# A change to a kernel

A Trainium2 kernel in raw Bass. Each change is traced through the code before it is run; then its result is given, and at the end why.

## The inputs

From the reference program:

~~~python
kernel_name = 'mk_macaron_d1_jaxref_r4_7d5bcb'
_drawn_inputs = setup_inputs
def setup_inputs(seed: int=0):
    np.random.seed(seed)
    _w = jnp.asarray
    def _L0_attn_setup():
        import jax, jax.numpy as jnp
        import numpy as np
        LOCAL_RADIUS = 127
        TOKENS_PER_BLOCK = 16
        NEG = -1000000000.0
        def _concat_3_blocks(x):
            p = jnp.pad(x, [(0, 0), (1, 1), (0, 0), (0, 0), (0, 0)])
            return jnp.concatenate([p[:, :-2], p[:, 1:-1], p[:, 2:]], axis=2)
        def _softmax_with_extra_logit(x, axis=-1):
            m = jnp.maximum(jax.lax.stop_gradient(x.max(axis, keepdims=True)), 0)
            unnorm = jnp.exp(x - m)
            denom = unnorm.sum(axis, keepdims=True) + jnp.exp(-m)
            return unnorm / denom
        key = jax.random.key(seed)
        ks = jax.random.split(key, 5)
        B, L, D, H, dh = (2, 1024, 256, 16, 64)
        return {'x': jax.random.normal(ks[0], (B, L, D), jnp.float32), 'Wq': jax.random.normal(ks[1], (D, H, dh), jnp.float32) * 0.02, 'Wk': jax.random.normal(ks[2], (D, H, dh), jnp.float32) * 0.02, 'Wv': jax.random.normal(ks[3], (D, H, dh), jnp.float32) * 0.02, 'Wo': jax.random.normal(ks[4], (H, dh, D), jnp.float32) * 0.02}
    _L0_attn_in = _L0_attn_setup()
    def _L0_ffn_setup():
        import jax, jax.numpy as jnp
        import numpy as np
        EPS = 1e-08
        def _ternary_linear(x, w):
            alpha = jnp.mean(jnp.abs(w))
            w_t = jnp.sign(w) * (jnp.abs(w) > 0.5 * alpha).astype(w.dtype)
            w_q = w + jax.lax.stop_gradient(w_t - w)
            d = x.shape[-1]
            rms = jnp.sqrt(jnp.sum(x * x, axis=-1, keepdims=True)) / jnp.sqrt(jnp.asarray(d, x.dtype))
            x_norm = x / (rms + EPS)
            return jnp.einsum('bsd,fd->bsf', x_norm, w_q)
        key = jax.random.key(seed)
        k1, k2, k3 = jax.random.split(key, 3)
        d_model, d_ff = (256, 1024)
        B, S = (4, 1024)
        x = jax.random.normal(k1, (B, S, d_model), dtype=jnp.float32)
        w_up = jax.random.normal(k2, (d_ff, d_model), dtype=jnp.float32) * 0.02
        w_down = jax.random.normal(k3, (d_model, d_ff), dtype=jnp.float32) * 0.02
        return {'x': x, 'w_up': w_up, 'w_down': w_down}
    _L0_ffn_in = _L0_ffn_setup()
    _d = {'L0_attn_x': _L0_attn_in['x'], 'L0_attn_Wq': _L0_attn_in['Wq'], 'L0_attn_Wk': _L0_attn_in['Wk'], 'L0_attn_Wv': _L0_attn_in['Wv'], 'L0_attn_Wo': _L0_attn_in['Wo'], 'L0_ffn_w_up': _L0_ffn_in['w_up'], 'L0_ffn_w_down': _L0_ffn_in['w_down']}
    _x0 = _d['L0_attn_x']
    _d['L0_attn_x'] = jax.random.normal(jax.random.fold_in(jax.random.key(seed), 1), (4, 2048, 256), dtype=_x0.dtype)
    del _x0
    return _d
def setup_inputs(seed=0):
    import zlib
    import numpy as np
    out = dict(_drawn_inputs(seed))
    spreads = {}
    factors = {'L0_attn_Wq': 2.959, 'L0_attn_Wk': 3.139}
    for name, (base, spread) in spreads.items():
        noise = np.random.default_rng([zlib.crc32(name.encode()), seed]).standard_normal(out[name].shape)
        drawn = base * np.exp(spread * noise) if base else spread * noise
        out[name] = jnp.asarray(drawn.astype(out[name].dtype))
    for name, factor in factors.items():
        out[name] = (out[name] * factor).astype(out[name].dtype)
    return out
~~~

## The kernel

This version passes the check below. Parts that the changes do not touch are left out, as marked.

~~~python
import concourse.bass as bass
import numpy as np
from concourse import mybir
from contextlib import ExitStack
F32 = mybir.dt.float32
# ... lines 6 to 11 stand in the diff
AX_XY = mybir.AxisListType.XY
RMAX = bass.bass_isa.ReduceOp.max
RADD = bass.bass_isa.ReduceOp.add
P = 128
D = 256
KD = D // P
FF = 1024
NF = FF // P
H, DH = 16, 64
HD = H * DH
NPAIR = H // 2
BATCH, SEQ = 4, 2048
NBLK = BATCH * SEQ // P
BLK_PER_BATCH = SEQ // P
TB = 4
TOK = TB * P
NTILE = NBLK // TB
GROUP = 16
GPB = P // GROUP
LN_EPS = 1e-5
RMS_EPS = 1e-8
# ... lines 33 to 38 stand in the diff
        def sb(name, shape, dt):
            return ctx.enter_context(nc.sbuf_tensor(name, shape, dt))
        self.x = sb("x_resident", [P, FRONT + NBLK + BEHIND, D], F32)
        self.w_up = sb("w_up_ternary_T", [P, KD, FF], F16)
        self.w_down = sb("w_down_ternary_T", [P, NF, D], F16)
# ... lines 44 to 50 stand in the diff
        self.qk_scale = sb("qk_scale", [P, 1], F32)
        self.neg_qk_scale = sb("neg_qk_scale", [P, 1], F32)
        self.vo_scale = sb("vo_scale", [P, 1], F32)
    def block(self, n):
        return self.x[:, FRONT + n, :] if isinstance(n, int) else self.x[:, bass.ds(n + FRONT, 1), :].rearrange("p a d -> p (a d)")
def prepare(nc, w, x_in, wq, wk, wv, wo, w_up, w_down):
    with ExitStack() as ctx:
        def sb(name, shape, dt):
            return ctx.enter_context(nc.sbuf_tensor(name, shape, dt))
        def sem(name):
            return ctx.enter_context(nc.semaphore(name))
# ... lines 62 to 64 left out
        tern_up = sb("tern_up", [P, NF, D], F16)
        tern_down = sb("tern_down", [P, KD, FF], F16)
        positive = sb("positive", [P, NF * D], F16)
# ... lines 68 to 75 left out
        turned = [ctx.enter_context(nc.psum_tensor(f"turned{i}", [P, 4, P], F16)) for i in range(2)]
        up_loaded, down_loaded, raw_loaded = sem("up_loaded"), sem("down_loaded"), [sem(f"raw_{n}_loaded") for n in "qkvo"]
        x_loaded = sem("first_x_loaded")
        pool_step, consts_ready = sem("pool_step"), sem("consts_ready")
# ... lines 80 to 100 left out
        def _(pool):
            for t in (w.ident32, w.ident16, w.mask):
                nc.gpsimd.memset(t[:], 0.0).then_inc(pool_step, 1)
            nc.gpsimd.memset(w.group16[:], 1.0).then_inc(pool_step, 1)
            pool.wait_ge(pool_step, 4)
            for t in (w.ident32, w.ident16):
                nc.gpsimd.affine_select(out=t[:], in_=t[:], compare_op=ALU.not_equal, fill=1.0, base=0,
                                        pattern=[[-1, P]], channel_multiplier=1).then_inc(consts_ready, 1)
            nc.gpsimd.affine_select(out=w.group16[:], in_=w.group16[:], compare_op=ALU.is_ge, fill=0.0,
                                    base=0, pattern=[[-GROUP, GPB]], channel_multiplier=1).then_inc(pool_step, 1)
            pool.wait_ge(pool_step, 5)
# ... lines 112 to 122 stand in the diff
            nc.gpsimd.partition_all_reduce(wmax_all[:], wmax[:], P, RMAX).then_inc(wmax_everywhere, 1)
        @block.vector
        def _(dve):
            steps = [0]
            def step(ins):
                steps[0] += 1
                ins.then_inc(dve_step, 1)
# ... lines 130 to 144 left out
            for n, (src, dst) in enumerate(((raw_up, tern_up), (raw_down, tern_down))):
# ... lines 146 to 148 left out
                nc.vector.scalar_tensor_tensor(out=flat_out, in0=flat_in, scalar=thr[:, n:n + 1], in1=positive[:],
                                               op0=ALU.is_gt, op1=ALU.subtract).then_inc(tern_ready, 1)
# ... lines 151 to 161 left out
            step(nc.vector.scalar_tensor_tensor(out=w.qk_scale[:], in0=pow2[:, 0:1], scalar=DH ** -0.5,
                                                in1=pow2[:, 1:2], op0=ALU.mult, op1=ALU.mult))
            nc.vector.tensor_scalar(w.neg_qk_scale[:], w.qk_scale[:], -1.0, None, ALU.mult)
            nc.vector.tensor_tensor(w.vo_scale[:], pow2[:, 2:3], pow2[:, 3:4], ALU.mult)
            for n, dst in enumerate([*w.wqkv, w.wo]):
                flat = dst[:].rearrange("p s a b -> p s (a b)")
                dve.wait_ge(high_ready, n + 1)
                nc.vector.scalar_tensor_tensor(out=flat[:, LO], in0=raw[n][:], scalar=inv2[:, n:n + 1],
# ... lines 170 to 176 stand in the diff
                    pe.wait_ge(turn_copied, n - 1)
                for j in range(4):
                    m = (4 * n + j) % 16
                    if n < 4:
                        k, f = divmod(m, NF)
                        src = tern_up[:, f, k * P:(k + 1) * P]
                    else:
                        f, k = divmod(m, KD)
                        src = tern_down[:, k, f * P:(f + 1) * P]
                    last = nc.tensor.transpose(turned[n % 2][:, j, :], src, w.ident16[:])
                last.then_inc(turn_done, 1)
        @block.scalar
        def _(act):
            up = w.w_up[:].rearrange("p k f -> p (k f)")
            down = w.w_down[:].rearrange("p f d -> p (f d)")
            for n in range(8):
                act.wait_ge(turn_done, n + 1)
                dst = (up if n < 4 else down)[:, (n % 4) * 512:(n % 4 + 1) * 512]
                nc.scalar.activation(dst, turned[n % 2][:].rearrange("p a b -> p (a b)"),
                                     ACT.Copy).then_inc(turn_copied, 1)
            act.wait_ge(inv2_ready, 1)
            for n, dst in enumerate([*w.wqkv, w.wo]):
                nc.scalar.activation(dst[:, HI].rearrange("p a b -> p (a b)"), raw[n][:], ACT.Copy,
                                     scale=inv2[:, n:n + 1]).then_inc(high_ready, 1)
def ffn_phase(nc, w, x_in=None, out=None):
    first = x_in is not None
    tag = "a" if first else "c"
    with ExitStack() as ctx:
        def sb(name, shape, dt):
            return ctx.enter_context(nc.sbuf_tensor(f"{name}_{tag}", shape, dt))
        def psum(name, shape, dt=F32):
            return ctx.enter_context(nc.psum_tensor(f"{name}_{tag}", shape, dt))
        def sem(name):
            return ctx.enter_context(nc.semaphore(f"{name}_{tag}"))
# ... lines 211 to 219 left out
        xt = [[sb(f"xT{s}{b}", [P, KD, TOK], F16) for b in range(2)] for s in "hl"]
        h = sb("h", [P, NF, TOK], F32)
        hs = [[sb(f"h{s}{b}", [P, NF, TOK], F16) for b in range(2)] for s in "hl"]
# ... lines 223 to 235 left out
        xn2s = [sb(f"x_normed2{s}", [P, TB, D], F16) for s in "hl"]
# ... lines 237 to 245 left out
        turned, xhi_ready, xlo_ready = sem("turned"), sem("xhi_ready"), sem("xlo_ready")
# ... lines 247 to 253 left out
        def separate(eng):
            eng.sem_inc(passed, 1)
        block = ctx.enter_context(nc.Block())
        def tiles(eng, step):
            step(0, 0)
            step(1, 1)
            with eng.Fori(1, NTILE // 2 - 1) as pair:
                step(pair * 2, 0)
                step(pair * 2 + 1, 1)
            for t in range(NTILE - 2, NTILE + (2 if first else 1)):
                step(t, t % 2)
# ... lines 265 to 267 left out
        def _(sp):
            if first:
                src = x_in.rearrange("b (n p) d -> p (b n) d", p=P)
                def load(t, b):
                    if not known(t) or t >= PRELOADED + 2:
                        sp.wait_ge(x_loaded[b], (t - b) * 8 - 16)
                        separate(sp)
# ... lines 275 to 282 left out
            if out is not None:
                dst = out.rearrange("b (n p) d -> p (b n) d", p=P)
                with sp.Fori(0, NTILE) as t:
                    sp.wait_ge(y_added, t * TB + TB)
                    separate(sp)
# ... lines 288 to 291 left out
        def _(pool):
# ... lines 293 to 299 left out
            def h_lo(t, b, c):
# ... lines 301 to 303 left out
                f = slice(2 * c, 2 * c + 2)
                nc.gpsimd.tensor_tensor(hs[LO][b][:, f], h[:, f], hs[HI][b][:, f],
                                        ALU.subtract).then_inc(hlo_ready, 1)
            def step(t, b):
                busy = not known(t) or t < NTILE
                earlier = first and (not known(t) or t >= 2)
                if known(t) and t == 0:
                    if first:
                        pool.sem_inc(xn2lo_ready, 1)
# ... lines 313 to 324 left out
                if earlier:
                    pool.wait_ge(xn2hi_ready, t - 1)
                    pool.wait_ge(g_done, t - 1)
                    nc.gpsimd.tensor_tensor(xn2s[LO][:], xn2[:], xn2s[HI][:], ALU.subtract).then_inc(xn2lo_ready, 1)
# ... lines 329 to 331 left out
            tiles(pool, step)
        @block.vector
        def _(dve):
            count = {"base": 0, "n": 0}
            def step_of(ins):
                count["n"] += 1
                ins.then_inc(dve_step, 1)
                dve.wait_ge(dve_step, count["base"] + count["n"])
            def normalise_begin(t, b):
                if first and (not known(t) or t >= PRELOADED):
                    dve.wait_ge(x_loaded[b], (t - b) * 8)
                    separate(dve)
# ... lines 344 to 346 left out
                separate(dve)
# ... lines 348 to 354 left out
            def normalise_end(t):
# ... lines 356 to 360 left out
                if not known(t) or t >= 1:
                    dve.wait_ge(turned, t * 2)
# ... lines 363 to 365 left out
            def x_lo(t, b):
                for k in range(KD):
                    dve.wait_ge(xhi_ready, t * 2 + k + 1)
                    nc.vector.tensor_tensor(xt[LO][b][:, k], xT_ps[:, k], xt[HI][b][:, k],
# ... lines 370 to 394 left out
            def second_begin(t):
                dve.wait_ge(y_added, t * TB + TB)
                separate(dve)
# ... lines 398 to 400 left out
                separate(dve)
# ... lines 402 to 411 left out
            def g_split(t):
                dve.wait_ge(g_done, t + 2)
                at = (slice(t * TB * GPB, (t + 1) * TB * GPB) if known(t) else bass.ds(t * (TB * GPB), TB * GPB))
                step_of(nc.vector.tensor_copy(w.g[:, :, HI, at], g_ps[:]))
                nc.vector.tensor_tensor(w.g[:, :, LO, at], g_ps[:], w.g[:, :, HI, at],
                                        ALU.subtract).then_inc(g_copied, 1)
            def step(t, b):
# ... lines 419 to 422 left out
                if known(t) and t == 0:
                    if first:
                        dve.sem_inc(g_copied, 1)
# ... lines 426 to 457 left out
            with dve.Fori(1, NTILE // 2 - 1) as pair:
                count["base"], count["n"] = (pair - 1) * per_round + before, 0
# ... lines 460 to 462 left out
            count["base"], count["n"] = before + per_round * (NTILE // 2 - 2), 0
# ... lines 464 to 466 left out
        def _(pe):
            def turn(t):
                for k in range(KD):
# ... lines 470 to 475 left out
                    last.then_inc(turned, 1)
            def up(t, b, pair):
                if pair == 0:
                    pe.wait_ge(xlo_ready, t * 2 + 2)
                for f in (2 * pair, 2 * pair + 1):
# ... lines 481 to 483 left out
                    for k in range(KD):
                        for s in (HI, LO):
# ... lines 486 to 496 left out
            def down(t, b, c):
# ... lines 498 to 500 left out
                for f in range(NF):
                    if c == 0 and f % 2 == 0:
                        pe.wait_ge(hlo_ready, t * 4 + f // 2 + 1)
                    for s in (HI, LO):
# ... lines 505 to 508 left out
            def side(t):
                pe.wait_ge(xn2lo_ready, t + 2)
                pe.wait_ge(g_copied, t + 1)
                for k in range(KD):
                    for c in range(TB):
                        for s in (HI, LO):
                            last = nc.tensor.matmul(g_ps[:, k, c * GPB:(c + 1) * GPB],
                                                    xn2s[s][:, c, k * P:(k + 1) * P], w.group16[:],
                                                    start=(s == HI), stop=(s == LO))
                last.then_inc(g_done, 1)
            def step(t, b):
                if known(t) and t == 0:
                    if first:
                        pe.sem_inc(g_done, 1)
# ... lines 523 to 535 left out
            tiles(pe, step)
        @block.scalar
        def _(act):
            def x_hi(t, b):
                for k in range(KD):
                    act.wait_ge(turned, t * 2 + k + 1)
                    if not known(t) or t >= 2:
                        act.wait_ge(up_done, (t - 1) * NF)
                    nc.scalar.activation(xt[HI][b][:, k], xT_ps[:, k], ACT.Copy).then_inc(xhi_ready, 1)
            def hidden(t, b, pair):
# ... lines 546 to 550 left out
                both = slice(2 * pair, 2 * pair + 2)
# ... lines 552 to 554 left out
                nc.scalar.activation(hs[HI][b][:, both], h[:, both], ACT.Copy).then_inc(hhi_ready, 1)
# ... lines 556 to 558 left out
            def step(t, b):
                if known(t) and t == 0:
                    x_hi(0, 0)
                for pair in range(4):
# ... lines 563 to 566 left out
                    if pair == 1 and first and (not known(t) or t >= 2):
                        act.wait_ge(xn2_ready, (t - 1) * TB)
                        act.wait_ge(g_done, t - 1)
                        nc.scalar.activation(xn2s[HI][:], xn2[:], ACT.Copy).then_inc(xn2hi_ready, 1)
            tiles(act, step)
def attention_phase(nc, w):
    V1, Q0, XTR, Q1, K0, YT1, K1, OUTP, YT0, V0 = PLAIN = range(10)
    SK0, SK1, SV0, SV1 = range(10, 14)
    FIRST_ORDER = [SK1, V1, Q0, XTR, Q1, SV1, K0, YT1, K1, OUTP, YT0, V0]
    LAST_ORDER = [V1, Q0, XTR, Q1, K0, YT1, K1, OUTP, SK0, YT0, V0, SV0]
# ... lines 577 to 581 left out
    LAST_SIDE = {13: SK0, 15: SV0}
    TURNS = (XTR, YT1, YT0)
    KEYS, QUERIES, VALUES = (K0, K1, SK0, SK1), (Q0, Q1), (V0, V1, SV0, SV1)
    SECOND = (K1, Q1, V1, SK1, SV1, YT1)
    N_PIECES = {k: 1 if k in TURNS else 4 if k == OUTP else 2 for k in range(14)}
    NI = len(PLAIN)
    RING = 4
    SIDE = RING
    U = RING * H
# ... lines 591 to 597 stand in the diff
    PRE_ITEMS = len(PRE)
    PRE_KEYS = sum(kind in KEYS for kind in PRE_ORDER)
    with ExitStack() as ctx:
        def sb(name, shape, dt):
            return ctx.enter_context(nc.sbuf_tensor(name, shape, dt))
        def psum(name, shape, dt=F32):
            return ctx.enter_context(nc.psum_tensor(name, shape, dt))
        def sem(name):
            return ctx.enter_context(nc.semaphore(name))
        stats = sb("b_stats", [P, 6], F32)
        mv = sb("b_mean_var", [P, 2], F32)
        var_eps = sb("b_var_eps", [P, 1], F32)
        minus_half = sb("b_minus_half", [P, 1], F32)
        rstd = sb("b_rstd", [P, 1], F32)
        xn = sb("b_x_normed", [P, D], F32)
        xt = [sb(f"b_xT{n}", [P, KD, 2, P], F16) for n in range(2)]
        staged = sb("staged", [P, 2, HD], F16)
# ... lines 615 to 622 stand in the diff
        extra = sb("extra_logit", [P, 2, H], F32)
        denom = sb("denominator", [P, H // 2], F32)
        rden = sb("inv_denominator", [P, H // 2], F32)
        y = [sb(f"y{n}", [P, HD // 2], F32) for n in range(2)]
        yt = sb("yT_parts", [P, 2, NPAIR, P], F16)
        score_ps = [psum(f"score_ps{n}", [P, 4 * P]) for n in range(2)]
        turn_ps = [psum(f"turn_ps{n}", [P, 4 * P]) for n in range(2)]
        y_ps = [psum(f"y_ps{n}", [P, HD // 2]) for n in range(2)]
        item_ps = [psum(f"item_ps{n}", [P, 4 * P]) for n in range(2)]
        class Events:
            def __init__(self, name, ahead=0):
                self.sem, self.ahead = sem(name), ahead
            def wait(self, eng, n):
# ... lines 636 to 646 stand in the diff
        item_done = sem("item_done")
        hi_done = sem("hi_done")
        lo_done = sem("lo_done")
        var_done, rstd_done, xn_done = sem("b_var_done"), sem("b_rstd_done"), sem("b_xn_done")
        k_copied, q_copied = sem("k_copied"), sem("q_copied")
        dve_step, cleared, half_set = sem("b_dve_step"), sem("b_cleared"), sem("half_set")
        y_cleared = sem("y_cleared")
        passed = sem("b_passed")
        block = ctx.enter_context(nc.Block())
        def separate(eng):
            eng.sem_inc(passed, 1)
        class At:
            def __init__(self, b, i):
                self.first, self.last = (isinstance(i, int) and i == 0), (isinstance(i, int) and i == ROUNDS - 1)
                self.round = b * ROUNDS + i
                self.heads = self.round * U
                self.halves = self.round * (2 * RING)
                self.blocks = self.round * RING
                sides = b * 4 + (0 if self.first else 2)
                self.items = self.round * (NI * RING) + (sides + PRE_ITEMS)
                self.his = self.round * ((NI - 1) * RING) + (sides + PRE_ITEMS)
                self.keys = self.round * (2 * RING) + (b * 2 + (PRE_KEYS if self.first else PRE_KEYS + 1))
                self.orders = [PLAIN] * RING
                if self.first:
                    self.orders = [FIRST_ORDER] + [PLAIN] * (RING - 1)
                if self.last:
                    self.orders = [PLAIN] * (RING - 1) + [LAST_ORDER]
# ... lines 674 to 686 left out
            def place(self, j, kind):
# ... lines 688 to 695 left out
        class End(At):
            def __init__(self):
                self.first = self.last = False
                self.heads, self.halves, self.blocks = NBLK * H, NBLK * 2, NBLK
                self.items = PRE_ITEMS + 4 * BATCH + NI * NBLK
                self.his = PRE_ITEMS + 4 * BATCH + (NI - 1) * NBLK
# ... lines 702 to 706 left out
        def side_item(at, j, h):
            if at.first and j == 0:
                return FIRST_SIDE.get(h)
            if at.last and j == RING - 1:
                return LAST_SIDE.get(h)
# ... lines 712 to 715 left out
        def due(at, u):
            j, h = divmod(u, H)
            if u == 0:
                return [] if at.first else [(-1, k) for _, k in finished(at, -1, H - 1)]
            return finished(at, j, h - 1) if h else finished(at, j - 1, H - 1)
        def due_late(at, u):
            return finished(at, RING - 1, H - 1) if at.last and u == U - 1 else []
        def batches(eng, body):
            with eng.Fori(0, BATCH) as b:
                body(At(b, 0), b)
# ... lines 726 to 744 stand in the diff
        def _(sp):
            def copy_keys(slot, c):
                cols = slice(512 * c, 512 * c + 512)
                for parity in range(2):
                    for part in range(2):
                        rows, to = slice(64 * parity, 64 * parity + 64), slice(64 * part, 64 * part + 64)
                        sp.dma_start(kr[to, slot, :, parity, cols], staged[rows, :, cols]).then_inc(k_copied, 16)
            def copy_queries(which, c):
                cols = slice(512 * c, 512 * c + 512)
                for parity in range(2):
                    for part in range(2):
                        rows, to = slice(64 * parity, 64 * parity + 64), slice(64 * part, 64 * part + 64)
                        sp.dma_start(qs[to, which, parity, cols], staged[rows, part, cols]).then_inc(q_copied, 16)
            keys = queries = 0
            for index, (kind, n) in enumerate(PRE):
                if kind in KEYS:
# ... lines 761 to 763 left out
                    copy_keys(SIDE if kind == SK0 else n, int(kind in SECOND))
# ... lines 765 to 771 left out
            def keys_item(at, j, kind, slot, copied):
                sp.wait_ge(lo_done, at.item(j, kind) + 1)
                separate(sp)
                sp.wait_ge(k_copied, copied * DUPS)
                separate(sp)
                copy_keys(slot, int(kind in SECOND))
            def body(at, b):
                for j in range(RING):
                    scores_done.wait(sp, at.heads + H * j - 1)
                    separate(sp)
                    copied = at.keys_before(j)
                    for kind in at.orders[j]:
                        if kind in QUERIES:
                            c = int(kind in SECOND)
                            sp.wait_ge(lo_done, at.item(j, kind) + 1)
                            separate(sp)
                            sp.wait_ge(q_copied, ((at.blocks + j + 1) * 2 + c) * DUPS)
                            separate(sp)
                            copy_queries((j + 1) % 2, c)
                        elif kind in (K0, K1):
                            keys_item(at, j, kind, (j + 2) % RING, copied)
                            copied = copied + 1
                        elif kind in (SK0, SK1):
                            if kind == SK0:
                                scores_done.wait(sp, at.heads + H * j + H // 2 - 1)
                                separate(sp)
                            keys_item(at, j, kind, SIDE, copied)
# ... lines 799 to 803 left out
        def _(pool):
            nc.gpsimd.memset(minus_half[:], -0.5).then_inc(half_set, 1)
            pool.wait_ge(half_set, 1)
            def inverse_deviation(n):
                pool.wait_ge(var_done, n + 1)
                nc.gpsimd.tensor_tensor(rstd[:], var_eps[:], minus_half[:], ALU.pow).then_inc(rstd_done, 1)
            def body(at, b):
                for u in range(U):
                    j, h = divmod(u, H)
# ... lines 813 to 829 stand in the diff
                for k in tiles:
                    for m, (a, b) in enumerate(((HI, HI), (HI, LO), (LO, HI))):
                        last = nc.tensor.matmul(out, left(k, a), right(k, b), start=(k == 0 and m == 0),
                                                stop=(k == n - 1 and m == 2))
                return last
            def bank_free(index, gap):
                pe.wait_ge(lo_done, index - (gap - 1))
            def project(kind, bank, source, pieces=(0, 1)):
                c = int(kind in SECOND)
                if kind not in VALUES:
                    wt = w.wqkv[1 if kind in KEYS else 0]
                    for r in range(4):
                        if r // 2 in pieces:
                            cols = slice((4 * c + r) * P, (4 * c + r + 1) * P)
                            last = parts(bank[:, r * P:(r + 1) * P], lambda k, s: wt[:, s, k, cols], source, range(KD), KD)
                else:
                    cols = slice(512 * c, 512 * c + 512)
                    last = parts(bank[:], source, lambda k, s: w.wqkv[2][:, s, k, cols], pieces, KD)
# ... lines 848 to 854 left out
            def turn_y(h, e):
                bank = y_ps[h]
                y_done.wait(pe, e)
# ... lines 858 to 870 left out
            def scores(at, u):
                j, h = divmod(u, H)
                pair, parity = divmod(h, 2)
                max_done.wait(pe, at.heads + u - 2)
                if h == 0:
                    pe.wait_ge(k_copied, at.keys_before(j) * DUPS)
                    pe.wait_ge(q_copied, (at.blocks + j + 1) * 2 * DUPS)
                if h == H // 2 and at.first and j == 0:
                    pe.wait_ge(k_copied, (at.keys_before(j) + 1) * DUPS)
# ... lines 880 to 889 stand in the diff
                        last = nc.tensor.matmul(out[:, t * P:(t + n) * P], q, kr[:, slot:slot + n, part, parity, cols],
                                                start=not started, stop=(not todo and part == LO),
                                                skip_group_check=True)
                        started = True
# ... lines 894 to 900 stand in the diff
            def values(at, v):
                j, h = divmod(v, H)
                if h == 0:
                    pe.wait_ge(lo_done, at.item(j, V1) + 1)
                if h == H // 2:
# ... lines 906 to 915 stand in the diff
                return lambda k, s: w.g[:, k, s, bass.ts(b, P)]
            def block_item(at, b, j, kind, pieces):
                index = at.item(j, kind)
                bank, gap = at.place(j, kind)
                if kind == XTR:
                    y_done.wait(pe, at.halves + 2 * j - 1)
                    turn_x(bank, at.blocks + j + 2)
# ... lines 923 to 934 left out
                elif kind in (SK0, SV0):
# ... lines 936 to 942 left out
            for index, (kind, n) in enumerate(PRE):
# ... lines 944 to 950 left out
                project(kind, pre_bank(index), side_source(0) if kind in (SK0, SV0) else block_source(n))
            def body(at, b):
                for u in range(U):
                    j, h = divmod(u, H)
                    turn_probs(at, u - TURN_LAG)
# ... lines 956 to 960 left out
                        if kind not in TURNS:
                            block_item(at, b, j, kind, (piece,))
                    if h == XTR_SLOT:
                        block_item(at, b, j, XTR, (0,))
                    if side in (SK0, SV0, SV1):
                        block_item(at, b, j, side, (0, 1))
                    values(at, u - PV_LAG)
# ... lines 968 to 974 stand in the diff
            pe.sem_inc(scores_done.sem, 1)
            batches(pe, body)
            end = End()
            turn_probs(end, -2)
            values(end, -3)
            turn_probs(end, -1)
            values(end, -2)
            values(end, -1)
            turn_y(1, end.halves - 1)
            pe.wait_ge(lo_done, end.items)
            project_out(item_ps[0], end.items)
        def destination(kind, part, xt_parity, slot):
# ... lines 987 to 991 left out
            if kind in VALUES:
                return vr[:, slot, part, 512 * c:512 * c + 512]
# ... lines 994 to 998 left out
        def ring_slot(j, kind):
            return SIDE if kind in (SK0, SK1, SV0, SV1) else (j + (1 if kind == V1 else 2)) % RING
        @block.scalar
        def _(act):
            def high(kind, index, bank, xt_parity, slot, waits=()):
                act.wait_ge(item_done, index + 1)
                for s, n in waits:
                    act.wait_ge(s, n)
                dst, src = destination(kind, HI, xt_parity, slot), result(kind, bank)
                nc.scalar.activation(dst, src, ACT.Copy).then_inc(hi_done, 1)
# ... lines 1009 to 1021 stand in the diff
                    return
                copied = at.keys_before(j) if j >= 0 else 0
                starts = at.first and j == 0
                waits = []
                if kind == Q0:
                    waits = [(k_copied, (copied if starts else copied - 1) * DUPS)]
                if kind == SK1:
# ... lines 1029 to 1031 left out
                if kind in (K0, K1):
                    waits = [(q_copied, ((at.blocks + j + 1) * 2 + 1 + (kind == K1)) * DUPS)]
                if kind == SK0:
                    waits = [(k_copied, (copied + 1) * DUPS)]
                if kind == V0:
                    waits = [(pv_done.sem, at.heads + H * j + pv_done.ahead)]
                if kind == SV0:
                    waits = [(pv_done.sem, at.heads + (H * j + H // 2) + pv_done.ahead)]
# ... lines 1040 to 1066 stand in the diff
        def _(dve):
            count = {"base": 0, "n": 0}
            def step(ins):
                count["n"] += 1
                ins.then_inc(dve_step, 1)
                dve.wait_ge(dve_step, count["base"] + count["n"])
            def low(kind, hi_index, bank, xt_parity, slot):
                dve.wait_ge(hi_done, hi_index + 1)
                dst, hi = (destination(kind, part, xt_parity, slot) for part in (LO, HI))
                src = result(kind, bank)
# ... lines 1077 to 1083 stand in the diff
                dve.wait_ge(item_done, index + 1)
                nc.vector.scalar_tensor_tensor(out=w.block(n), in0=bank[:, 0:D], scalar=w.vo_scale[:],
                                               in1=w.block(n), op0=ALU.mult, op1=ALU.add).then_inc(lo_done, 1)
            def statistics(n):
                step(nc.vector.bn_stats(stats[:], w.block(n)))
                separate(dve)
                step(nc.vector.bn_aggr(mv[:], stats[:]))
                nc.vector.tensor_scalar(var_eps[:], mv[:, 1:2], LN_EPS, None, ALU.add).then_inc(var_done, 1)
# ... lines 1092 to 1097 left out
            def normalise_y(at, v, items_before):
                j, h = divmod(v, H)
                eight = slice(h - 7, h + 1)
                extra_done.wait(dve, at.halves + 2 * j + half(v))
                step(nc.vector.tensor_tensor(denom[:], sums[:, j % 2, eight], extra[:, j % 2, eight], ALU.add))
                step(nc.vector.reciprocal(rden[:], denom[:]))
                pv_done.wait(dve, at.heads + v)
                dve.wait_ge(item_done, items_before)
                nc.vector.tensor_tensor(y[half(v)][:].rearrange("p (h e) -> p h e", h=8),
                                        y_ps[half(v)][:].rearrange("p (h e) -> p h e", h=8),
                                        rden[:].unsqueeze(2).broadcast_to([P, 8, DH]),
# ... lines 1109 to 1112 left out
            for index, (kind, n) in enumerate(PRE):
                low(kind, index, pre_bank(index), n % 2, SIDE if kind == SV0 else n)
# ... lines 1115 to 1117 left out
            def item(at, j, kind):
                if kind == OUTP:
                    add_out(at.item(j, kind), at.blocks + j - 1, at.place(j, kind)[0])
                else:
                    low(kind, at.hi(j, kind), at.place(j, kind)[0], j % 2, ring_slot(j, kind))
            before = count["n"]
            PER_ROUND = RING * (2 + 2 * 2)
            def body(at, b):
# ... lines 1126 to 1141 stand in the diff
                    if h == NORM_SLOT:
                        normalise_x(at.blocks + j + 3, at.item(j, XTR) + 1)
                    if h in (3, 11):
                        normalise_y(at, u - 4, at.before(j))
# ... lines 1146 to 1152 stand in the diff
            batches(dve, body)
            end = End()
            count["base"], count["n"] = before + PER_ROUND * BATCH * ROUNDS, 0
            turned_low(end, -2)
            turned_low(end, -1)
            normalise_y(end, -1, end.items)
            low(YT1, end.his, y_ps[1], 0, 0)
            add_out(end.items + 1, NBLK - 1, item_ps[0])
# ... lines 1161 to 1183 left out
~~~

## The check

Each version is built for the chip and then run in the instruction-level simulator with its race detector on. The run must end, and the outputs must be finite and agree with the reference within bounds. A version can fail by a data race, a semaphore race, a deadlock, NaN or inf, wrong values, a read of memory that it has not written, or a refusal by the build. The simulator fills memory that was never written with NaN and refuses most reads of bytes that still belong to an earlier tile.

## Change 1, to the kernel above

~~~diff
--- before.py
+++ after.py
@@ -6,6 +6,7 @@
 F16 = mybir.dt.float16
 BF16 = mybir.dt.bfloat16
 I32 = mybir.dt.int32
+U16 = mybir.dt.uint16
 ALU = mybir.AluOpType
 ACT = mybir.ActivationFunctionType
 AX_X = mybir.AxisListType.X
@@ -33,6 +34,7 @@
 NEG = -1.0e30
 FRONT, BEHIND = 1, 3
 HI, LO = 0, 1
+INNER, FIRST, LAST = 0, 1, 2
 PRELOADED = 2
 class Persistent:
     def __init__(self, nc, ctx):
@@ -44,7 +46,7 @@
         self.wqkv = [sb(f"w{n}_split", [P, 2, KD, HD], F16) for n in "qkv"]
         self.wo = sb("wo_split", [P, 2, NPAIR, D], F16)
         self.g = sb("side_sums_T", [P, KD, 2, (BATCH + 1) * P], F16)
-        self.mask = sb("mask", [P, 4 * P], BF16)
+        self.mask = sb("mask", [P, 3, 3 * P], BF16)
         self.ident32 = sb("ident32", [P, P], F32)
         self.ident16 = sb("ident16", [P, P], F16)
         self.group16 = sb("group_one_hot", [P, GPB], F16)
@@ -112,11 +114,10 @@
             nc.gpsimd.affine_select(out=w.group16[:], in_=w.group16[:], compare_op=ALU.is_ge, fill=0.0,
                                     base=GROUP - 1, pattern=[[GROUP, GPB]],
                                     channel_multiplier=-1).then_inc(consts_ready, 1)
-            left, right = w.mask[:, 0:P], w.mask[:, 3 * P:4 * P]
-            nc.gpsimd.affine_select(out=left, in_=left, compare_op=ALU.is_gt, fill=NEG,
-                                    base=0, pattern=[[1, P]], channel_multiplier=-1).then_inc(consts_ready, 1)
-            nc.gpsimd.affine_select(out=right, in_=right, compare_op=ALU.is_gt, fill=NEG,
-                                    base=0, pattern=[[-1, P]], channel_multiplier=1).then_inc(consts_ready, 1)
+            for place, compare, sign in ((INNER, ALU.not_equal, 1), (FIRST, ALU.is_gt, 1), (LAST, ALU.is_gt, -1)):
+                outer = w.mask[:, place, 0:P]
+                nc.gpsimd.affine_select(out=outer, in_=outer, compare_op=compare, fill=NEG, base=0,
+                                        pattern=[[-sign, P]], channel_multiplier=sign).then_inc(consts_ready, 1)
             pool.wait_ge(absum_ready, 2)
             nc.gpsimd.partition_all_reduce(absum_all[:], absum[:], P, RADD).then_inc(absum_everywhere, 1)
             pool.wait_ge(wmax_ready, 4)
@@ -170,7 +171,7 @@
                                                in1=flat[:, HI], op0=ALU.mult, op1=ALU.subtract)
         @block.tensor
         def _(pe):
-            pe.wait_ge(consts_ready, 5)
+            pe.wait_ge(consts_ready, 6)
             for n in range(8):
                 pe.wait_ge(tern_ready, 1 + n // 4)
                 if n >= 2:
@@ -591,7 +592,7 @@
     ROUNDS = BLK_PER_BATCH // RING
     DUPS = 4 * 16
     STATS_SLOT, NORM_SLOT = 12, 13
-    TURN_LAG, PV_LAG = 2, 3
+    EXP_LAG, TURN_LAG, PV_LAG = 1, 2, 3
     PRE = [(XTR, 0), (K0, 0), (K1, 0), (XTR, 1), (V0, 0), (V1, 0), (K0, 1), (K1, 1), (V0, 1), (Q0, 0), (Q1, 0),
            (SV0, 0), (SK0, 0)]
     PRE_ORDER = [kind for kind, _ in PRE]
@@ -615,8 +616,8 @@
         qs = sb("q_stacked", [P, 2, 2, HD], F16)
         kr = sb("k_twice", [P, RING + 1, 2, 2, HD], F16)
         vr = sb("v_parts", [P, RING + 1, 2, HD], F16)
-        probs = [sb(f"probs{n}", [P, 4 * P], F32) for n in range(2)]
-        pt = [sb(f"probsT{n}", [P, 2, 4 * P], F16) for n in range(2)]
+        probs = [sb(f"probs{n}", [P, 3 * P], F32) for n in range(2)]
+        pt = [sb(f"probsT{n}", [P, 2, 5 * P], F16) for n in range(2)]
         score_max = sb("score_max", [P, 2, H], F32)
         bias = sb("exp_bias", [P, 2, H], F32)
         sums = sb("prob_sums", [P, 2, H], F32)
@@ -636,11 +637,13 @@
                 eng.wait_ge(self.sem, n + 1 + self.ahead)
         scores_done = Events("scores_done", 1)
         max_done = Events("max_done", 2)
-        bias_done = Events("bias_done")
+        bias_done = Events("bias_done", 1)
         exp_done = Events("exp_done", 2)
         turned = Events("b_turned", TURN_LAG)
         pthi_done = Events("pthi_done", TURN_LAG)
         ptlo_done = Events("ptlo_done", TURN_LAG + 2)
+        merged = Events("merged")
+        parted = Events("parted", TURN_LAG + 1)
         pv_done = Events("pv_done", PV_LAG + 2)
         extra_done = Events("extra_done", 1)
         y_done = Events("y_done", 2)
@@ -726,19 +729,27 @@
                 with eng.Fori(1, ROUNDS - 1) as i:
                     body(At(b, i), b)
                 body(At(b, ROUNDS - 1), b)
-        LEFT, MIDDLE, OWN, RIGHT = range(4)
-        def tiles(at, v):
+        OUTER, MIDDLE, OWN, LEFT, RIGHT = range(5)
+        BEYOND = 3
+        merged_cols = slice(0, 3 * P)
+        def place_of(at, v):
             j = v // H
             if at.first and j == 0:
-                return range(MIDDLE, RIGHT + 1)
+                return FIRST
             if (at.last and j == RING - 1) or (at.first and j < 0) or isinstance(at, End):
-                return range(LEFT, OWN + 1)
-            return range(LEFT, RIGHT + 1)
-        def columns(at, v):
-            t = tiles(at, v)
-            return slice(t[0] * P, (t[-1] + 1) * P)
-        def slot_of_tile(j, t):
-            return {LEFT: (j - 1) % RING, MIDDLE: SIDE, OWN: j % RING, RIGHT: (j + 1) % RING}[t]
+                return LAST
+            return INNER
+        def score_tiles(at, v):
+            j, place = v // H, place_of(at, v)
+            left, right = (j - 1) % RING, (j + 1) % RING
+            tiles = [(OUTER, right if place == FIRST else left), (MIDDLE, SIDE), (OWN, j % RING)]
+            return tiles + ([(BEYOND, right)] if place == INNER else [])
+        def value_tiles(at, v):
+            j, place = v // H, place_of(at, v)
+            left, right = (j - 1) % RING, (j + 1) % RING
+            inner = [(MIDDLE, SIDE), (OWN, j % RING)]
+            return inner + ([(LEFT, left), (RIGHT, right)] if place == INNER
+                            else [(OUTER, right if place == FIRST else left)])
         def half(v):
             return (v % H) // (H // 2)
         @block.sync
@@ -813,17 +824,36 @@
                     max_done.wait(pool, at.heads + u)
                     nc.gpsimd.tensor_tensor(bias[:, j % 2, h:h + 1], score_max[:, j % 2, h:h + 1],
                                             w.neg_qk_scale[:], ALU.mult).then_inc(bias_done.sem, 1)
+                    part_outer(at, u - TURN_LAG)
                     if h == STATS_SLOT:
                         inverse_deviation(at.blocks + j + 3)
+            def part_outer(at, v):
+                ptlo_done.wait(pool, at.heads + v)
+                pv_done.wait(pool, at.heads + v - 2)
+                if place_of(at, v) != INNER:
+                    parted.wait(pool, at.heads + v - 1)
+                    pool.sem_inc(parted.sem, 1)
+                    return
+                separate(pool)
+                for t, sign in ((LEFT, 1), (RIGHT, -1)):
+                    last = nc.gpsimd.affine_select(out=pt[v % 2][:, :, t * P:(t + 1) * P], in_=pt[v % 2][:, :, 0:P],
+                                                   compare_op=ALU.is_gt, fill=0.0, base=0,
+                                                   pattern=[[0, 2], [-sign, P]], channel_multiplier=sign)
+                last.then_inc(parted.sem, 1)
+            pool.sem_inc(parted.sem, 1)
+            pool.sem_inc(bias_done.sem, 1)
             inverse_deviation(0)
             nc.gpsimd.memset(vr[:, 2:], 0.0).then_inc(cleared, 1)
             inverse_deviation(1)
             for t in (*probs, *pt, yt):
                 nc.gpsimd.memset(t[:], 0.0).then_inc(cleared, 1)
             nc.gpsimd.memset(sums[:], 1.0).then_inc(cleared, 1)
+            nc.gpsimd.memset(bias[:], 0.0).then_inc(cleared, 1)
             nc.gpsimd.memset(extra[:], 1.0).then_inc(cleared, 1)
             inverse_deviation(2)
             batches(pool, body)
+            part_outer(End(), -2)
+            part_outer(End(), -1)
         @block.tensor
         def _(pe):
             def parts(out, left, right, tiles, n):
@@ -880,10 +910,10 @@
                 out = score_ps[u % 2]
                 cols = slice(pair * P, (pair + 1) * P)
                 q = qs[:, j % 2, parity, cols]
-                todo, started = list(tiles(at, u)), False
+                todo, started = score_tiles(at, u), False
                 while todo:
-                    t, slot, n = todo[0], slot_of_tile(j, todo[0]), 1
-                    while n < len(todo) and slot_of_tile(j, todo[n]) == slot + n:
+                    (t, slot), n = todo[0], 1
+                    while n < len(todo) and todo[n][1] == slot + n:
                         n += 1
                     todo = todo[n:]
                     for part in (HI, LO):
@@ -894,7 +924,7 @@
                 last.then_inc(scores_done.sem, 1)
             def turn_probs(at, v):
                 exp_done.wait(pe, at.heads + v)
-                for t in tiles(at, v):
+                for t in (OUTER, MIDDLE, OWN):
                     last = nc.tensor.transpose(turn_ps[v % 2][:, t * P:(t + 1) * P],
                                                probs[v % 2][:, t * P:(t + 1) * P], w.ident32[:])
                 last.then_inc(turned.sem, 1)
@@ -906,10 +936,12 @@
                     pe.wait_ge(lo_done, at.item(j, YT1) + 1)
                 ptlo_done.wait(pe, at.heads + v)
                 out = y_ps[half(v)][:, (h % 8) * DH:(h % 8 + 1) * DH]
-                passes = [(t, a, b) for t in tiles(at, v) for a, b in ((HI, HI), (HI, LO), (LO, HI))]
-                for n, (t, a, b) in enumerate(passes):
+                passes = [(t, slot, a, b) for t, slot in value_tiles(at, v) for a, b in ((HI, HI), (HI, LO), (LO, HI))]
+                for n, (t, slot, a, b) in enumerate(passes):
+                    if n == 6:
+                        parted.wait(pe, at.heads + v)
                     last = nc.tensor.matmul(out, pt[v % 2][:, a, t * P:(t + 1) * P],
-                                            vr[:, slot_of_tile(j, t), b, h * DH:(h + 1) * DH],
+                                            vr[:, slot, b, h * DH:(h + 1) * DH],
                                             start=(n == 0), stop=(n == len(passes) - 1))
                 last.then_inc(pv_done.sem, 1)
             def side_source(b):
@@ -968,7 +1000,7 @@
                     for kind, piece in PIECES[h]:
                         if kind in (YT0, YT1):
                             block_item(at, b, j, kind, (piece,))
-            pe.wait_ge(cleared, 8)
+            pe.wait_ge(cleared, 9)
             pe.wait_ge(y_cleared, 1)
             pe.wait_ge(lo_done, PRE_ITEMS)
             pe.sem_inc(pv_done.sem, 2)
@@ -1009,13 +1041,12 @@
             def turned_high(at, v):
                 turned.wait(act, at.heads + v)
                 pv_done.wait(act, at.heads + v - 2)
-                cols = columns(at, v)
-                nc.scalar.activation(pt[v % 2][:, HI, cols], turn_ps[v % 2][:, cols], ACT.Copy).then_inc(pthi_done.sem, 1)
+                nc.scalar.activation(pt[v % 2][:, HI, merged_cols], turn_ps[v % 2][:, merged_cols], ACT.Copy).then_inc(pthi_done.sem, 1)
             for index, (kind, n) in enumerate(PRE):
                 waits = {(K0, 1): [(k_copied, DUPS)], (K1, 1): [(k_copied, 2 * DUPS)],
                          (Q0, 0): [(k_copied, 3 * DUPS)], (Q1, 0): [(k_copied, 4 * DUPS)],
                          (SK0, 0): [(q_copied, DUPS)],
-                         (SV0, 0): [(cleared, 8)]}.get((kind, n), [])
+                         (SV0, 0): [(cleared, 9)]}.get((kind, n), [])
                 high(kind, index, pre_bank(index), n % 2, SIDE if kind == SV0 else n, waits)
             def item(at, j, kind):
                 if kind == OUTP:
@@ -1040,27 +1071,29 @@
                 if kind == SV1:
                     waits = [(pv_done.sem, at.heads + pv_done.ahead)]
                 high(kind, at.item(j, kind), at.place(j, kind)[0], j % 2, ring_slot(j, kind), waits)
+            def exponentials(at, v):
+                j, h = divmod(v, H)
+                bias_done.wait(act, at.heads + v)
+                head = probs[v % 2][:]
+                nc.scalar.activation(head, head, ACT.Exp, bias=bias[:, j % 2, h:h + 1],
+                                     scale=w.qk_scale[:], accum_out=sums[:, j % 2, h:h + 1]).then_inc(exp_done.sem, 1)
+                if h % 8 == 7:
+                    eight = slice(h - 7, h + 1)
+                    nc.scalar.activation(extra[:, j % 2, eight], bias[:, j % 2, eight],
+                                         ACT.Exp).then_inc(extra_done.sem, 1)
             def body(at, b):
                 for u in range(U):
-                    j, h = divmod(u, H)
                     turned_high(at, u - TURN_LAG)
+                    exponentials(at, u - EXP_LAG)
                     for n, kind in due(at, u):
                         item(at, n, kind)
-                    bias_done.wait(act, at.heads + u)
-                    head = probs[u % 2][:, columns(at, u)]
-                    nc.scalar.activation(head, head, ACT.Exp, bias=bias[:, j % 2, h:h + 1],
-                                         scale=w.qk_scale[:], accum_out=sums[:, j % 2, h:h + 1]).then_inc(exp_done.sem, 1)
-                    if h % 8 == 7:
-                        eight = slice(h - 7, h + 1)
-                        nc.scalar.activation(extra[:, j % 2, eight], bias[:, j % 2, eight],
-                                             ACT.Exp).then_inc(extra_done.sem, 1)
                     for n, kind in due_late(at, u):
                         item(at, n, kind)
-            act.sem_inc(exp_done.sem, exp_done.ahead)
-            act.sem_inc(extra_done.sem, extra_done.ahead)
+            act.sem_inc(exp_done.sem, 1)
             batches(act, body)
             end = End()
             turned_high(end, -2)
+            exponentials(end, -1)
             turned_high(end, -1)
             high(YT1, end.items, y_ps[1], 0, 0)
         @block.vector
@@ -1077,7 +1110,7 @@
                 nc.vector.tensor_tensor(dst, src, hi, ALU.subtract).then_inc(lo_done, 1)
             def turned_low(at, v):
                 pthi_done.wait(dve, at.heads + v)
-                cols = columns(at, v)
+                cols = merged_cols
                 nc.vector.tensor_tensor(pt[v % 2][:, LO, cols], turn_ps[v % 2][:, cols], pt[v % 2][:, HI, cols],
                                         ALU.subtract).then_inc(ptlo_done.sem, 1)
             def add_out(index, n, bank):
@@ -1126,16 +1159,25 @@
                 count["base"], count["n"] = at.round * PER_ROUND + before, 0
                 for u in range(U):
                     j, h = divmod(u, H)
+                    late = list(due(at, u))
+                    turned.wait(dve, at.heads + u - 2)
                     scores_done.wait(dve, at.heads + u)
-                    turned.wait(dve, at.heads + u - 2)
+                    place = place_of(at, u)
+                    if place == INNER:
+                        separate(dve)
+                        nc.vector.copy_predicated(score_ps[u % 2][:, 0:P], w.mask[:, LAST, 0:P].bitcast(U16),
+                                                  score_ps[u % 2][:, BEYOND * P:(BEYOND + 1) * P]
+                                                  ).then_inc(merged.sem, 1)
+                    else:
+                        dve.sem_inc(merged.sem, 1)
+                    turned_low(at, u - TURN_LAG)
+                    merged.wait(dve, at.heads + u)
                     separate(dve)
-                    cols = columns(at, u)
-                    nc.vector.tensor_tensor_reduce(out=probs[u % 2][:, cols], in0=score_ps[u % 2][:, cols],
-                                                   in1=w.mask[:, cols],
+                    nc.vector.tensor_tensor_reduce(out=probs[u % 2][:], in0=score_ps[u % 2][:, merged_cols],
+                                                   in1=w.mask[:, place, :],
                                                    scale=1.0, scalar=0.0, op0=ALU.add, op1=ALU.max,
                                                    accum_out=score_max[:, j % 2, h:h + 1]).then_inc(max_done.sem, 1)
-                    turned_low(at, u - TURN_LAG)
-                    for n, kind in due(at, u):
+                    for n, kind in late:
                         item(at, n, kind)
                     if h == STATS_SLOT:
                         statistics(at.blocks + j + 3)
@@ -1146,7 +1188,7 @@
                     for n, kind in due_late(at, u):
                         item(at, n, kind)
                 assert count["n"] == PER_ROUND
-            dve.wait_ge(cleared, 8)
+            dve.wait_ge(cleared, 9)
             dve.sem_inc(max_done.sem, max_done.ahead)
             dve.sem_inc(ptlo_done.sem, 2)
             dve.sem_inc(y_done.sem, 1)
~~~

### Trace

**Step 1. Hunks in order.**
- `U16`, `INNER, FIRST, LAST = 0, 1, 2`: new names.
- `w.mask`: `[P, 4P]` becomes `[P, 3, 3P]` BF16, with three `affine_select` fills; PE waits `consts_ready` 6.
- `EXP_LAG = 1`. `probs` shrinks to 3P and `pt` grows to 5P.
- Events: `bias_done` ahead 1, new `merged` (0) and `parted` (3).
- Tile helpers become `place_of`, `score_tiles`, `value_tiles`.
- Pool gains `part_outer`, two initial increments, a `bias` memset and two tail calls.
- PE: scores by (tile, slot), three transposes, values order with a `parted` wait, `cleared` 9.
- ACT: `exponentials` lags by one; initial increments change.
- DVE: `copy_predicated`, and `turned_low` moves before the max.

**Step 2. Masks.** The zero memset covers the whole tensor. INNER fills where `p - c == 0`. FIRST keeps `p - c > 0`, which is the old right mask. LAST keeps `c - p > 0`, the old left mask. `consts_ready` gets 2 + 1 + 3 = 6, matching the wait.

**Step 3. Is the merge right?** LAST is nonzero for `c <= p`, so `copy_predicated` takes the right neighbour's score there and leaves the left score at `c > p`. The diagonal holds a right score, and INNER turns it to NEG. Old left visibility was `c > p` and right was `c < p`, so one tile holds both.

**Step 4. Operands of `copy_predicated`.** Output is fp32 PSUM, the mask is SBUF, the data is PSUM. That is one PSUM tensor input, which the Trainium skill's PSUM page permits. The output is 4 bytes wide and all starts are at partition 0. Whether a u16 predicate may accompany fp32 data the Trainium skill does not say. Zero bf16 bits are a zero predicate.

**Step 5. Score tiles and slots.** j=0 INNER: slots 3, 4, 0, 1 give runs (3,4) at columns 0-1 and (0,1) at 2-3. j=1: 0; 4; 1,2. j=3: 2; 4; 3; 0. FIRST: 1; 4; 0. LAST: 2; 4; 3. Four tiles fill exactly one 2 KiB bank. Only the first matmul has `start`, so the others overwrite on clear bits and LO adds.

**Step 6. `place_of` at edges.** For v=-1 in a batch's first round it gives LAST, the previous batch's last block. In a middle round j=-1 gives INNER. `End` gives LAST. Parities hold because RING is even.

**Step 7. Splitting after transposition.** In `pt` partitions are keys and columns queries. LEFT keeps `key - query > 0`, RIGHT keeps `query - key > 0`, for both HI and LO through `[0, 2]`. LEFT is 384:512 and RIGHT 512:640, inside 5P. Input and output are SBUF, and each Pool core stays on its own partitions. The increment sits on the second select only; each Q7 is FIFO and completion needs all eight, so the first is finished too.

**Step 8. `pt` hazards.** Can `turned_high(v+2)` overwrite OUTER while Pool reads it? It waits `pv_done` for v; `values(v)` waits `parted` at n=6, and its increment follows both selects. Can Pool overwrite LEFT/RIGHT under PE? `pv_done.wait(pool, at.heads + v - 2)` closes it. Pool's reads follow `ptlo_done`, which follows `pthi_done`.

**Step 9. Counts.** `parted`: initial 1; v=-2 waits 1 and increments to 2; v=-1 waits 2 and gives 3; v=0 waits 3 and gives 4, and PE's wait for v=0 is 4. The wait before `sem_inc` keeps a sequencer increment from passing an unfinished select. `merged`: u=0 gives 1, wait 1; each trip waits its own value. `bias_done`: initial 1, head 0 gives 2, wait 2. `exp_done`: initial 1 plus the dummy v=-1 gives 2; head 0 gives 3, wait 3. `extra_done`: the dummy has h=15, so it replaces the old initial 1.

**Step 10. The dummy exponential.** Its `bias_done` wait is met before the memsets, so does it read unwritten bytes? ACT already passed `(SV0, 0): [(cleared, 9)]`: vr 1, probs 2, pt 2, yt 1, sums, bias, extra make 9. It writes ones to `probs[1]`, a sum of 384, and `extra` 1. `values(-1)` then meets slots 2, 3 and the SIDE upper columns, all zeroed; V0 and SV1 wait for `pv_done` past v=-1. The result is finite and goes to the front scratch block.

**Step 11. Deadlock, middle trip u.** PE transposes u-2 after exp(u-2), ACT trip u-1. ACT then copies high, then exp(u-1), needing bias from Pool trip u-1. DVE needs scores(u) and high(u-2), neither needing max(u). Pool's `part_outer(u-2)` needs low(u-2) and pv(u-4), from PE trip u-1. PE's values(u-3) needs `parted` from Pool trip u-1. At u=12 `part_outer` does not need the statistics that follow it. `normalise_y` at h=11 needs extra from ACT trip 8, and at h=3 from ACT trip 0 of that block. Every edge goes back or forward within a trip. The tail does exp(-1) before PE's last transpose, and Pool's two tail calls feed the last values.

**Step 12. Score and probability buffers.** `copy_predicated` follows `scores_done`, and the max follows `merged`. PE reuses the bank after `max_done(u-2)`. The max writes `probs[u%2]` after `turned(u-2)`. `turn_ps` is rewritten after PE waited `ptlo_done(u-4)`.

**Step 13. Space, attention phase, bytes per partition.** Persistent: 69632 + 4096 + 4096 + 24576 + 8192 + 5120 + 2304 + 512 + 256 + 16 + 12 = 118812. Attention: 44 + 1024 + 2048 + 4096 + 8192 + 40960 + 20480 + 3072 + 5120 + 512 + 64 + 4096 + 4096 = 93804. The total is 212616 against 229376 - 16384, about 208 KiB. That leaves at most a few hundred bytes, and less if small tensors round up to 32. It fits on these figures; any further builder reserve is not shown. The growth is 1280 bytes, all from the mask.

**Step 14. Weighing.** No ordering or value fault came out. The riskiest new access is Pool's read of `pt` OUTER, closed by `parted.wait(pe, at.heads + v)` before `pv_done`. What stays open is the tight space sum and the predicate dtype, both refusals by the build if anything. The forecast is a pass.

Verdict before the run: it passes the check (chance of passing: 77 in 100).

### Result

The version passed the check.

## Why change 1 passed

A near version failed with a semaphore race:

~~~text
SemaphoreRace: Pool (I-5167) increments semaphore 158:parted from 243 to 244 and is not ordered after PE (I-12559)'s wait for it >= 243, which can be met by Pool (I-5160) (incremented it to 243) and also by this update: on hardware the wait may pass after either.
~~~

From that version to this one:

~~~diff
--- before.py
+++ after.py
@@ -832,4 +832,5 @@
                 pv_done.wait(pool, at.heads + v - 2)
                 if place_of(at, v) != INNER:
+                    parted.wait(pool, at.heads + v - 1)
                     pool.sem_inc(parted.sem, 1)
                     return
~~~

The fragile place is `part_outer` where the inner heads of a batch end. An inner head raises `parted` when its second `affine_select` completes. The next head, in the `LAST` block, raises it with `pool.sem_inc(parted.sem, 1)`, which runs on the sequencer. The PSUM skill page states the rule: a sequencer instruction waits only for earlier instructions to be dispatched, not completed.

PE waits for n + 1 + 3, so >= 243 is head 239, the last head of block 14. Head 240 raises the count to 244. The ids fit: I-5160 is likely head 239's select, I-5167 head 240's bare increment, and I-12559 PE's wait in `values`.

`ptlo_done` for 240 and `pv_done` for 238 say nothing about head 239's select. The near version lacks `parted.wait(pool, at.heads + v - 1)`, so its increment could supply the 243 early, and PE might then read LEFT and RIGHT of `pt` unfinished (not run). With the line, Pool waits for >= 243 before incrementing, so only the select can meet PE's wait. The first dummy head's wait is for 1, met by the initial increment.

The trace in hindsight. Step 9 decided it: "The wait before `sem_inc` keeps a sequencer increment from passing an unfinished select" is exactly what the near version's message shows. Step 14 ranks PE's `parted` wait as the closing line; that wait is sound only because of the Pool wait in step 9. The recount agrees: 212616 bytes against about 208 KiB, `cleared` 9, `consts_ready` 6. The pass settles step 13's doubt about a builder reserve and step 4's about a u16 predicate with fp32 PSUM data, for this build and the simulator; the predicate on a chip is not run.

To carry over. When one semaphore is raised by engine instructions on some paths and by a bare `sem_inc` on others, check that the bare `sem_inc` is ordered behind the engine's own previous count by a wait or an explicit drain, or that it is ordered after the wait which that count is to meet, since the sequencer can run ahead of unfinished work.
